# A change to a kernel

A Trainium2 kernel in raw Bass for eight cores. Each change is traced through the code before it is run; then its result is given, and at the end why.

## The inputs

From the reference program:

~~~python
kernel_name = 'mk_seq_postln_d1_jaxref_1024_a810b8'
def setup_inputs(seed: int = 0):
    np.random.seed(seed)
    _w = jnp.asarray
    def _L0_attn_setup():
        import jax, jax.numpy as jnp
        import numpy as np
        D_MODEL = 1024
        NUM_HEADS = 16
        B, S = (1, 4096)
        key = jax.random.key(seed)
        kx, kq, kk, kv, ko = jax.random.split(key, 5)
        std = (1.0 / D_MODEL) ** 0.5
        def trunc(k):
            return std * jax.random.truncated_normal(k, -3.0, 3.0, (D_MODEL, D_MODEL), dtype=jnp.float32)
        return {'x': jax.random.normal(kx, (B, S, D_MODEL), dtype=jnp.float32), 'W_Q': trunc(kq), 'W_K': trunc(kk), 'W_V': trunc(kv), 'W_O': trunc(ko)}
    _L0_attn_in = _L0_attn_setup()
    def _L0_ffn_setup():
        import jax, jax.numpy as jnp
        import numpy as np
        DIM = 1024
        HID = 2816
        E = 8
        TOP_K = 2
        EPS = 1e-06
        def _rmsnorm(x, w):
            var = jnp.mean(jnp.square(x), axis=-1, keepdims=True)
            return x * jax.lax.rsqrt(var + EPS) * w
        key = jax.random.key(seed)
        ks = jax.random.split(key, 5)
        x = jax.random.normal(ks[0], (4, 2048, DIM), dtype=jnp.float32)
        norm_weight = jnp.ones((DIM,), dtype=jnp.float32)
        router_weight = jax.random.normal(ks[1], (E, DIM), dtype=jnp.float32) * 0.02
        gate_up_weight = jax.random.normal(ks[2], (E, 2 * HID, DIM), dtype=jnp.float32) * (0.02 / np.sqrt(E))
        down_weight = jax.random.normal(ks[3], (E, DIM, HID), dtype=jnp.float32) * (0.02 / np.sqrt(E))
        residual_alpha = jnp.float32(1.0)
        return {'x': x, 'norm_weight': norm_weight, 'router_weight': router_weight, 'gate_up_weight': gate_up_weight, 'down_weight': down_weight, 'residual_alpha': residual_alpha}
    _L0_ffn_in = _L0_ffn_setup()
    _d = {
        "L0_attn_x": _L0_attn_in["x"],
        "L0_attn_W_Q": _L0_attn_in["W_Q"],
        "L0_attn_W_K": _L0_attn_in["W_K"],
        "L0_attn_W_V": _L0_attn_in["W_V"],
        "L0_attn_W_O": _L0_attn_in["W_O"],
        "L0_ffn_norm_weight": _L0_ffn_in["norm_weight"],
        "L0_ffn_router_weight": _L0_ffn_in["router_weight"],
        "L0_ffn_gate_up_weight": _L0_ffn_in["gate_up_weight"],
        "L0_ffn_down_weight": _L0_ffn_in["down_weight"],
        "L0_ffn_residual_alpha": _L0_ffn_in["residual_alpha"],
    }
    _x0 = _d["L0_attn_x"]
    _d["L0_attn_x"] = jax.random.normal(jax.random.fold_in(jax.random.key(seed), 1), (4, 4096, 1024), dtype=_x0.dtype)
    del _x0
    return _d
~~~

## The kernel

This version passes the check below. Parts that the changes do not touch are left out, as marked.

~~~python
import numpy as np
import concourse.bass as bass
import concourse.mybir as mybir
from concourse.bass_utils import run_bass_kernel_spmd
F32 = mybir.dt.float32
BF16 = mybir.dt.bfloat16
I32 = mybir.dt.int32
AF = mybir.ActivationFunctionType
ALU = mybir.AluOpType
AX = mybir.AxisListType
D = 1024
S = 4096
B = 4
HID = 2816
E = 8
TOK = 2048
HC = HID // 128
NT = TOK // 128
# ... lines 19 to 23 left out
STEPS = [(s, k, p) for s in range(4) for k, p in enumerate(steps_of(s))]
NST = len(STEPS)
S0 = [sum(len(steps_of(x)) for x in range(s)) for s in range(5)]
NPAIR = 8
# ... lines 28 to 31 left out
LAST_TILES = [[], [0, 1], [2, 3, 4, 5], [6, 7, 8, 9, 10, 11]]
PARTS = {"K": 4, "Q": 4, "V": 4, "W": 4}
def tile_units(tt):
    out = [("W", 0, 2 * tt), ("T", 0, 2 * (tt - 2)), ("W", 0, 2 * tt + 1), ("T", 0, 2 * (tt - 2) + 1), ("L", 0, tt - 3)]
# ... lines 36 to 42 stand in the diff
            out.append((w[0], j + 1, 8 * (j % 2) + int(w[1:]) if w[0] == "V" else int(w[1:])))
    return out
def plan():
    at = [[] for _ in range(NPAIR * NST)]
    for j in range(NPAIR):
        for s in range(4):
            parts = [(u, q) for u in slot_units(j, s) for q in range(PARTS.get(u[0], 1))]
            steps = list(range(3 if j < NPAIR - 1 else 5, S0[s + 1] - S0[s]))
            for x, p in enumerate(parts):
                at[j * NST + S0[s] + steps[x * len(steps) // len(parts)]].append(p)
    return at
UNITS_AT = plan()
# ... lines 55 to 67 stand in the diff
        out.append(("K", 0, hw))
        if hw % 2 == 0:
            out.append(("Q", 0, hw // 2))
        out += [("V", 0, 2 * hw), ("V", 0, 2 * hw + 1), ("R", 0, hw)]
        if hw % 2 == 0:
            out.append(("R", 0, 8 + hw // 2))
    return out + [("B", 0, 0)]
UNO = {}
UEND = []
for u_ in first_units():
    UNO[u_] = len(UNO)
NFIRST = len(UNO)
for j_ in range(NPAIR):
    for s_, k_, _ in STEPS:
        for u_ in ended_at(j_ * NST + S0[s_] + k_):
            UNO[u_] = len(UNO)
# ... lines 84 to 90 stand in the diff
ROWNO = {u: i for i, u in enumerate(ROWS)}
def token_index(half):
    return np.concatenate([np.arange(128) + 128 * (8 * w + 2 * i + half) for w in range(4) for i in range(4)])
NBIG, NSML = 8, 7
ORDER = [0] + [t for i in range(NSML) for t in (i + 1, NBIG + i)]
# ... lines 96 to 109 stand in the diff
    xo = nc.dram_tensor("xo", [TOK, D], F32, kind="ExternalInput").ap()
    wqk = nc.dram_tensor("wqk", [8 * 128, 2 * D], F32, kind="ExternalInput").ap()
    wv = nc.dram_tensor("wv", [4 * 128, 8 * 256], F32, kind="ExternalInput").ap()
    wo = nc.dram_tensor("wo", [128, 8 * D], F32, kind="ExternalInput").ap()
    am = nc.dram_tensor("am", [128, 256], F32, kind="ExternalInput").ap()
    rtt = nc.dram_tensor("rtt", [128, 8 * E], F32, kind="ExternalInput").ap()
    nwt = nc.dram_tensor("nwt", [128, 8], F32, kind="ExternalInput").ap()
    idn = nc.dram_tensor("idn", [128, 128], F32, kind="ExternalInput").ap()
    blk = nc.dram_tensor("blk", [128, 2], F32, kind="ExternalInput").ap()
    nwb = nc.dram_tensor("nwb", [128, D], F32, kind="ExternalInput").ap()
    alb = nc.dram_tensor("alb", [128, 1], F32, kind="ExternalInput").ap()
    wgu = nc.dram_tensor("wgu", [E * HID, 2 * D], F32, kind="ExternalInput").ap()
    wdn = nc.dram_tensor("wdn", [E * HID, D], F32, kind="ExternalInput").ap()
# ... lines 123 to 129 stand in the diff
    out = nc.dram_tensor("out", [TOK, D], F32, kind="ExternalOutput").ap()
    cur = [(nc.sbuf_base + 63) // 64 * 64]
    def place(name, shape, dt):
        off = (cur[0] + 63) // 64 * 64
        cur[0] = off + int(np.prod(shape[1:])) * (2 if dt == BF16 else 4)
        assert cur[0] <= nc.sbuf_top, name
        return nc.alloc_sbuf_tensor_at(name, shape, dt, offset=off).ap()
    def place_at(name, shape, dt, off):
        assert off + int(np.prod(shape[1:])) * (2 if dt == BF16 else 4) <= nc.sbuf_top, name
        return nc.alloc_sbuf_tensor_at(name, shape, dt, offset=off).ap()
    smalls = place("smalls", [128, 8], F32)
    stat = place("stat", [128, 10 * NT], F32)
    lgs = place("lgs", [128, NT * E], F32)
    cs = place("cs", [128, NCST], F32)
    trib = place("trib", [128, 256], BF16)
# ... lines 145 to 150 stand in the diff
    idb = place("idb", [128, 128], BF16)
    widxs = place("widxs", [128, 15 * NSTG], I32)
    zt = place("zt", [128, 256], BF16)
    cw1 = place("cw1", [128, NT], F32)
    cw2 = place("cw2", [128, NT], F32)
# ... lines 156 to 172 left out
    oW = (cur[0] + 63) // 64 * 64
# ... lines 174 to 176 left out
    oL = (cur[0] + 63) // 64 * 64
    num = place("num", [128, 512], F32)
    den = place("den", [128, 512], F32)
    endA = cur[0]
    cur[0] = oY
    wob = place("wob", [128, 8 * D], BF16)
    xh = [place(f"xh{i}", [128, D], F32) for i in range(8)]
    xot = [place(f"xot{i}", [128, D], F32) for i in range(2)]
    nwsb = place("nwsb", [128, D], F32)
# ... lines 186 to 192 stand in the diff
    xt = [place(f"xt{i}", [128, 8 * 512], BF16) for i in range(2)]
    hid = place("hid", [128, HC * 512], BF16)
    oG = (cur[0] + 63) // 64 * 64
    gu = [place(f"gu{i}", [128, 2 * D], BF16) for i in range(RG)]
    wd = [place(f"wd{i}", [128, D], BF16) for i in range(RW)]
# ... lines 198 to 204 stand in the diff
    zb = [place_at(f"zb{i}", [128, D], F32, oG + 4096 * (9 + i)) for i in range(3)]
    sqd = place_at("sqd", [128, D], F32, oG + 4096 * 12)
    outsb = [place_at(f"outsb{i}", [128, D], F32, oG + 4096 * (13 + i)) for i in range(2)]
    sc = [nc.alloc_psum_tensor(f"sc{i}", [128, 1024], F32).ap() for i in range(2)]
    pa = [nc.alloc_psum_tensor(f"pa{i}", [128, 1024], F32).ap() for i in range(2)]
    pb = [t[:, h * 512:(h + 1) * 512] for t in sc + pa for h in range(2)]
# ... lines 211 to 214 left out
    def sem(name):
        return nc.alloc_semaphore(name=name)
    l_x = [sem(f"l_x{i}") for i in range(8)]
# ... lines 218 to 225 left out
    l_al = sem("l_al")
# ... lines 227 to 229 left out
    l_zero = sem("l_zero")
    l_tri = sem("l_tri")
    l_xres = sem("l_xres")
    l_sc = sem("l_sc")
    l_stg = sem("l_stg")
    l_idb = sem("l_idb")
    l_row = [sem(f"l_row{i}") for i in range(4)]
    l_gu = [sem(f"l_gu{i}") for i in range(RG)]
# ... lines 238 to 245 left out
    p_pv = sem("p_pv")
    p_rank = sem("p_rank")
    p_tr = sem("p_tr")
# ... lines 249 to 259 left out
    a_ue = sem("a_ue")
# ... lines 261 to 264 left out
    v_u1 = sem("v_u1")
# ... lines 266 to 274 left out
    v_xh = sem("v_xh")
    v_ntok = sem("v_ntok")
    v_res = sem("v_res")
# ... lines 278 to 283 stand in the diff
    v_ev = sem("v_ev")
    v_z = sem("v_z")
    v_mean = sem("v_mean")
    v_rstd = sem("v_rstd")
    v_step = sem("v_step")
# ... lines 289 to 301 left out
    def tensor_program(e):
# ... lines 303 to 305 left out
        def unit_part(slot, key, q):
# ... lines 307 to 309 left out
            if q == 0:
                if u >= 2:
                    e.wait_ge(v_u1, u - 1)
                if slot >= 1:
                    e.wait_ge(v_num, 2 * slot)
            if kind == "K" or kind == "Q":
                hw = i if kind == "K" else 2 * i
                c0 = D if kind == "K" else 0
                if q == 0:
                    e.wait_ge(l_wqk[j % 2], 16 * (j // 2 + 1))
                    e.wait_ge(l_x[hw], 16)
# ... lines 321 to 323 left out
            elif kind == "V":
                g = j // 2 if j == 0 else (j + 1) // 2
                if q == 0:
                    e.wait_ge(l_wv[g % 2], 16 * (g // 2 + 1))
                    e.wait_ge(l_x[i // 2], 16)
# ... lines 329 to 342 left out
            elif kind == "T":
                tt, half = i // 2, i % 2
                if i == 0:
                    e.wait_ge(l_idn, 16)
                e.wait_ge(v_xh, tt + 1)
# ... lines 348 to 353 stand in the diff
                    m = e.matmul(o[:, 0:E], xhT[i % 2][:, dc * 128:(dc + 1) * 128], wrt[:, dc * E:(dc + 1) * E],
                                 start=(dc == 0), stop=(dc == 7))
            else:
# ... lines 357 to 366 left out
        def scores(n):
# ... lines 368 to 371 left out
            if i == 0:
                e.wait_ge(v_u1, max(UNO[("K", j, 7)], UNO[("Q", j, 3)]) + 1)
# ... lines 374 to 379 left out
        def values(n):
# ... lines 381 to 386 left out
            if k == 0:
                e.wait_ge(v_u1, UEND[slot - 1] if slot > 0 else NFIRST)
# ... lines 389 to 396 left out
            m.then_inc(p_pv, 1)
        e.wait_ge(v_const, 1)
        for key in first_units():
            unit(-1, key)
        scores(0)
        for n in range(NQK):
# ... lines 403 to 406 left out
            for key, q in UNITS_AT[n]:
                unit_part(4 * j + s, key, q)
            if n > 0:
                values(n - 1)
# ... lines 411 to 422 stand in the diff
                e.wait_ge(v_xt, r)
# ... lines 424 to 430 stand in the diff
        dn = 0
        for i, (base, n) in enumerate(TILES):
            x = xt[i % 2]
            e.wait_ge(v_xt, ROWS0[i + 1])
            for hc in range(HC):
                g = HC * i + hc
                e.wait_ge(l_gu[g % RG], 16 * (g // RG + 1))
# ... lines 438 to 464 left out
    def scalar_program(e):
        def bound(j):
# ... lines 467 to 470 left out
            e.activation(b[:, 2:3], b[:, 1:2], AF.Exp, scale=0.5).then_inc(a_bd, 1)
        def denominator(slot):
# ... lines 473 to 475 left out
            e.activation(den[:, :], den[:, :], AF.Exp, scale=-1.0).then_inc(a_rl, 1)
        def moments(tt):
            e.wait_ge(v_z1, tt + 1)
            if tt >= 1:
                e.wait_ge(a_ssq, tt)
            e.activation(sqd1[:, :], xh[tt % 8][:, :], AF.Square, bias=col(nmean, tt), accum_out=col(ssq, tt)).then_inc(a_ssq, 1)
            e.wait_ge(a_ssq, tt + 1)
            e.activation(col(lnv, tt), col(ssq, tt), AF.Ln, scale=1.0 / D, bias=smalls[:, 0:1]).then_inc(a_lnv, 1)
            e.wait_ge(a_lnv, 2 * tt + 1)
            e.activation(col(rstd, tt), col(lnv, tt), AF.Exp, scale=-0.5).then_inc(a_rstd, 1)
        def normed_moments(tt):
            e.wait_ge(v_var, tt + 1)
# ... lines 488 to 493 stand in the diff
            s, k, parts = STEPS[i]
            w = sum(p[2] for p in parts)
            e.wait_ge(p_qk, n + 1)
            if n >= 3:
                e.wait_ge(p_pv, n - 2)
            if i == 0:
                e.wait_ge(v_bound, j + 1)
            e.activation(pt[n % 3].rearrange("p (h q) -> p h q", h=2)[:, :, 0:w],
                         sc[n % 2].rearrange("p (h q) -> p h q", h=2)[:, :, 0:w], AF.Exp, scale=0.125,
                         bias=bnd[j % 2][:, 3:4]).then_inc(a_exp, 1)
            if k == 3 and n > 3:
# ... lines 505 to 510 stand in the diff
                normed_moments(LN_AT[n - 2])
        if NQK in LN_AT:
            moments(LN_AT[NQK])
        denominator(4 * NPAIR - 1)
# ... lines 515 to 526 stand in the diff
                e.wait_ge(p_g, g + 1)
                if g >= 2:
                    e.wait_ge(v_hid, g - 1)
                e.activation(sil[g % 2][:, 0:nn], pb[g % 2][:, 0:nn], AF.Silu).then_inc(a_sil, 1)
        for tt in range(NT):
# ... lines 532 to 534 left out
            e.activation(sqd[:, :], zb[tt % 3][:, :], AF.Square, bias=rs[0][:, 2 * (tt % 3):2 * (tt % 3) + 1],
                         accum_out=rs[1][:, tt % 3:tt % 3 + 1]).then_inc(a_var, 1)
# ... lines 537 to 541 left out
            e.activation(rs[3][:, tt % 3:tt % 3 + 1], rs[2][:, tt % 3:tt % 3 + 1], AF.Exp, scale=-0.5).then_inc(a_rstd, 1)
# ... lines 543 to 545 left out
            e.activation(outsb[tt % 2][:, :], zb[tt % 3][:, :], AF.Identity, scale=rs[3][:, tt % 3:tt % 3 + 1],
                         bias=rs[4][:, tt % 3:tt % 3 + 1]).then_inc(a_out, 1)
    def vector_program(e):
        steps = [0]
        def step(op):
# ... lines 551 to 556 stand in the diff
        e.memset(smalls[:, 2:3], 1e-12)
        e.memset(smalls[:, 3:4], 2.5e-6)
        for i in range(2):
            e.memset(vv[i].rearrange("p (c w) -> p c w", w=192)[:, :, 64:128], 1.0)
        e.memset(zt[:, :], 0.0)
        e.engine_nop().then_inc(v_const, 1)
        def unit(slot, key):
# ... lines 564 to 567 left out
            if kind == "K":
                if j >= 2:
                    e.wait_ge(p_qk, (j - 1) * NST)
                e.tensor_copy(kT[j % 2][:, i * 512:(i + 1) * 512], o[:, :]).then_inc(v_u1, 1)
            elif kind == "Q":
                if j >= 2:
                    e.wait_ge(p_qk, (j - 1) * NST)
                e.tensor_copy(qT[j % 2][:, i * 512:(i + 1) * 512], o[:, :]).then_inc(v_u1, 1)
            elif kind == "V":
                g = j // 2 if j == 0 else (j + 1) // 2
                if g >= 2:
                    e.wait_ge(p_pv, 2 * (g - 1) * NST)
                e.tensor_copy(vv[g % 2][:, 2 * i * 384:(2 * i + 2) * 384].rearrange("p (c a w) -> p c a w", c=4, a=3)[:, :, 0:3:2, :],
                              o.rearrange("p (c a w) -> p c a w", c=4, a=2)).then_inc(v_u1, 1)
            elif kind == "R":
                if i == 0 and j > 0:
                    e.wait_ge(p_u1, UNO[("B", j - 1, 0)] + 1)
                e.tensor_reduce(kqm[:, i:i + 1], o[0:2, :], axis=AX.X, op=ALU.max).then_inc(v_u1, 1)
                if (kind, i) == LAST_ROW[j > 0]:
                    e.wait_ge(v_u1, u + 1)
# ... lines 588 to 590 left out
                    e.tensor_scalar(kqm[:, 14:16], cs[0:2, C_ID2:C_ID2 + 2], kqm[:, 12:13], None, ALU.mult).then_inc(v_dg, 1)
            elif kind == "B":
                if j >= 2:
                    e.wait_ge(a_exp, (j - 1) * NST)
                e.tensor_reduce(bnd[j % 2][:, 0:1], o[:, 0:2], axis=AX.X, op=ALU.max).then_inc(v_u1, 1)
                e.engine_nop().then_inc(v_bm, 1)
            elif kind == "T":
                tt, half = i // 2, i % 2
# ... lines 599 to 604 stand in the diff
            else:
                tt, half = i // 2, i % 2
                if half == 0:
                    e.wait_ge(l_xo[tt % 2], 16 * (tt // 2 + 1))
                    if tt >= 8:
                        e.wait_ge(l_xres, 16 * (tt - 7))
                        e.wait_ge(p_u1, UNO[("T", 0, 2 * (tt - 8) + 1)] + 1)
                e.scalar_tensor_tensor(xh[tt % 8][:, half * 512:half * 512 + 512], o[:, :], 1.0,
                                       xot[tt % 2][:, half * 512:half * 512 + 512], ALU.mult, ALU.add,
                                       accum_out=col(sA if half == 0 else sB, tt)).then_inc(v_u1, 1)
                if half == 1:
# ... lines 616 to 621 stand in the diff
        def sums_out(slot):
            e.wait_ge(p_pv, slot // 4 * NST + S0[slot % 4 + 1])
            e.tensor_copy(den[0:64, :], pa[slot % 2][64:128, 0:512]).then_inc(v_den, 1)
# ... lines 625 to 628 left out
        def weighted(slot):
# ... lines 630 to 632 left out
            e.tensor_tensor(y_sb[:, j * TOK + s * 512:j * TOK + (s + 1) * 512], num[:, :], den[:, :], ALU.mult).then_inc(v_y, 1)
        def normed(tt):
            e.wait_ge(a_rstd, 2 * tt + 1)
            e.tensor_scalar(col(msq, tt), col(ssq, tt), col(rstd, tt), col(rstd, tt), ALU.mult, ALU.mult).then_inc(v_var, 1)
            e.tensor_scalar(xh[tt % 8][:, :], xh[tt % 8][:, :], col(nmean, tt), col(rstd, tt), ALU.add, ALU.mult).then_inc(v_xh, 1)
        def expert_rows(tt):
            e.wait_ge(a_rstd, 2 * tt + 2)
            e.wait_ge(v_xh, tt + 1)
            e.scalar_tensor_tensor(ntok[:, tt * D:(tt + 1) * D], xh[tt % 8][:, :], col(r2s, tt), nwsb[:, :],
                                   ALU.mult, ALU.mult).then_inc(v_ntok, 1)
        e.wait_ge(l_cst, 16)
        for key in first_units():
# ... lines 645 to 647 left out
        for n in range(NQK):
# ... lines 649 to 651 left out
            for x, (c, q0, w, c0) in enumerate(parts):
                if k >= 8 * s:
# ... lines 654 to 656 left out
                    e.tensor_tensor(p3, p3, amb[:, m0:m0 + 128].unsqueeze(1).to_broadcast([128, 2, 128]), ALU.mult).then_inc(v_msk, 1)
# ... lines 658 to 667 left out
            if j == NPAIR - 1 and s == 0 and k == 3:
                e.wait_ge(l_nw, 16)
                e.wait_ge(l_rt, 32)
                for dc in range(8):
                    e.tensor_scalar(wrt[:, dc * E:(dc + 1) * E], wrt[:, dc * E:(dc + 1) * E], nwtb[:, dc:dc + 1], None, ALU.mult)
            if n - 1 in LN_AT:
# ... lines 674 to 679 stand in the diff
            if n + 1 >= NQK:
                normed(LN_AT[n])
        weighted(4 * NPAIR - 1)
        for n in LN_AT:
            if n + 3 >= NQK:
                expert_rows(LN_AT[n])
        for key in TAIL:
# ... lines 687 to 741 stand in the diff
        low = cs[:, C_LOW:C_LOW + 64].rearrange("p (a b) -> p a b", a=E)
        step(e.tensor_scalar(full, cnt, 512.0, None, ALU.is_ge))
        for k in (1024.0, 1536.0, 2048.0):
            step(e.scalar_tensor_tensor(full, cnt, k, full, ALU.is_ge, ALU.add))
        step(e.scalar_tensor_tensor(rem, full, -512.0, cnt, ALU.mult, ALU.add))
        step(e.scalar_tensor_tensor(key, rem, 8.0, cs[:, C_TIE:C_TIE + E], ALU.mult, ALU.add))
        step(e.tensor_tensor(sq8, key.unsqueeze(1).to_broadcast([128, E, E]), key.unsqueeze(2).to_broadcast([128, E, E]), ALU.is_gt))
        step(e.tensor_reduce(tmp, sq8, axis=AX.X, op=ALU.add))
# ... lines 750 to 758 left out
        step(e.tensor_reduce(cum, sq8, axis=AX.X, op=ALU.add))
        tex = rs[11][:, 8:8 + 15]
# ... lines 761 to 767 left out
        step(e.tensor_reduce(cum, sq8, axis=AX.X, op=ALU.add))
        step(e.tensor_tensor(rw[7][:, 64:120].rearrange("p (a b) -> p a b", a=7), cum.unsqueeze(1).to_broadcast([128, 7, E]),
                             cs[:, C_THR:C_THR + 7].unsqueeze(2).to_broadcast([128, 7, E]), ALU.is_le))
        step(e.tensor_reduce(tex[:, 8:15], rw[7][:, 64:120].rearrange("p (a b) -> p a b", a=7), axis=AX.X, op=ALU.add))
        step(e.tensor_scalar(tex[:, 8:15], tex[:, 8:15], 7.0, None, ALU.min))
        step(e.scalar_tensor_tensor(widxs.rearrange("p (a b) -> p a b", a=15), tex.unsqueeze(2).to_broadcast([128, 15, NSTG]), float(NSTG * 128),
# ... lines 774 to 779 stand in the diff
        step(e.tensor_tensor(dif, tmp, key, ALU.subtract))
        slot = rw[7]
        step(e.tensor_tensor(t3(slot), t3(rank), over_t(lim), ALU.is_ge))
        step(e.tensor_tensor(t3(slot), t3(slot), over_t(dif), ALU.mult))
        step(e.tensor_tensor(t3(slot), t3(slot), over_t(key), ALU.add))
# ... lines 785 to 790 left out
        e.tensor_copy(pos2[:, :], rs[1][:, 0:NT]).then_inc(v_pos, 1)
        def turned_out(i, tq):
            n = TILES[i][1]
            e.wait_ge(p_tr, ROWS0[i] + tq + 1)
            if i >= 2:
                e.wait_ge(p_u, HC * (i - 1))
            e.tensor_copy(xt[i % 2][:, 0:8 * n].rearrange("p (c t) -> p c t", c=8)[:, :, tq * 128:(tq + 1) * 128],
                          turned.rearrange("p (c t) -> p c t", c=8)).then_inc(v_xt, 1)
        for tq in range(4):
            turned_out(0, tq)
        dn = 0
        for i, (base, n) in enumerate(TILES):
            for hc in range(HC):
# ... lines 804 to 806 left out
                if i > 0 and hc == 0:
                    e.wait_ge(p_d, 2 * ROWS0[i])
                e.tensor_mul(hid[:, hc * 512:hc * 512 + n], sil[g % 2][:, 0:n], pb[2 + g % 2][:, 0:n]).then_inc(v_hid, 1)
                if i + 1 < len(TILES) and hc in TURN_AT[0:TILES[i + 1][1] // 128]:
                    turned_out(i + 1, TURN_AT.index(hc))
            for tq in range(n // 128):
                for half in range(2):
# ... lines 814 to 817 left out
                    e.tensor_copy(ev[r % NEV][:, half * 512:half * 512 + 512], pb[4 + dn % 3][:, :]).then_inc(v_ev, 1)
                    dn += 1
        def shift(tt):
            k = tt % 3
            e.wait_ge(a_rstd, 2 * NT + tt + 1)
            e.tensor_tensor(rs[4][:, k:k + 1], rs[0][:, 2 * k:2 * k + 1], rs[3][:, k:k + 1], ALU.mult).then_inc(v_rstd, 1)
        for tt in range(NT):
# ... lines 825 to 834 left out
            e.tensor_scalar(rs[0][:, 2 * k:2 * k + 1], rs[5][:, k:k + 1], -1.0 / D, None, ALU.mult).then_inc(v_mean, 1)
# ... lines 836 to 838 left out
    def gpsimd_program(e):
# ... lines 840 to 843 left out
        def load_x(hw):
            e.dma_start(out=xsb[:, hw * 4096:(hw + 1) * 4096], in_=xw[hw * 128:(hw + 1) * 128, :]).then_inc(l_x[hw], 16)
# ... lines 846 to 860 left out
        e.dma_start(out=trib[:, :], in_=tri[:, :]).then_inc(l_tri, 16)
# ... lines 862 to 864 left out
        def square(key):
# ... lines 866 to 868 left out
            e.wait_ge(v_u1, src + 1)
            if r >= 2:
                e.wait_ge(p_u1, UNO[ROWS[r - 2]] + 1)
            t = kT[j % 2][:, i * 512:(i + 1) * 512] if i < 8 else qT[j % 2][:, (i - 8) * 512:(i - 7) * 512]
            e.tensor_tensor(sq[r % 2][:, :], t, t, ALU.mult).then_inc(g_sq, 1)
        for key in ROWS[0:12]:
            square(key)
        staged = 0
        for n in range(NQK):
            j, i = n // NST, n % NST
            s, k, _ = STEPS[i]
            if n == (NPAIR - 1) * NST:
                e.wait_ge(p_u1, UNO[("K", 7, 7)] + 1)
                e.wait_ge(p_u1, UNO[("Q", 7, 3)] + 1)
                e.dma_start(out=wob.rearrange("p (c n) -> p c n", c=8), in_=wo.rearrange("p (c n) -> p c n", c=8)).then_inc(l_wot, 16)
            while staged < min((n + 1) * 2 * E * NSTG // (NQK - 24), 2 * E * NSTG):
                if n > 0:
                    e.wait_ge(p_pv, n)
                stage(staged)
                staged += 1
            for kind, jn, i in ended_at(n):
                if kind == "K" or kind == "Q":
                    square(("R", jn, i if kind == "K" else 8 + i))
                if (kind, i) == ("Q", 3) and jn <= NPAIR - 2:
                    load_wqk(jn + 1)
# ... lines 894 to 899 stand in the diff
            i, hc = g // HC, g % HC
            if hc in STG:
                k = NSTG * ORDER[i] + STG.index(hc)
                return staged, widxs[:, k:k + 1]
            k = HC * ORDER[i] + hc
            return table, widx[:, k:k + 1]
        def load_gu(g):
            if g >= RG:
                e.wait_ge(p_u, g - RG + 1)
            table, rows = rows_of(g, wgu, wgub)
            e.indirect_dma_start(out=gu[g % RG][:, :], out_offset=None, in_=table,
                                 in_offset=bass.IndirectOffsetOnAxis(ap=rows, axis=0)).then_inc(l_gu[g % RG], 16)
        def load_wd(w):
            if w >= RW:
                i = (w - RW) // HC
                e.wait_ge(p_d, 2 * ROWS0[i + 1])
# ... lines 916 to 932 stand in the diff
                w += 1
# ... lines 934 to 939 stand in the diff
            if tt >= 3:
                e.wait_ge(v_z, tt - 2)
            e.indirect_dma_start(out=y1[tt % 3][:, :], out_offset=None, in_=ys,
                                 in_offset=bass.IndirectOffsetOnAxis(ap=pos1[:, tt:tt + 1], axis=0)).then_inc(l_y1[tt % 3], 16)
            e.indirect_dma_start(out=y2[tt % 3][:, :], out_offset=None, in_=ys,
                                 in_offset=bass.IndirectOffsetOnAxis(ap=pos2[:, tt:tt + 1], axis=0)).then_inc(l_y2[tt % 3], 16)
# ... lines 946 to 957 stand in the diff
        e.dma_start(out=ident[:, :], in_=idn[:, :]).then_inc(l_idn, 16)
        for i in range(2):
            e.dma_start(out=xot[i][:, :], in_=xo[i * 128:(i + 1) * 128, :]).then_inc(l_xo[i], 16)
        for tt in range(NT):
            if tt + 2 < NT:
                e.wait_ge(v_z1, tt + 1)
# ... lines 964 to 983 stand in the diff
                e.dma_start(out=ys[base + tq * 128:base + (tq + 1) * 128, :], in_=ev[r % NEV][:, :]).then_inc(l_ys[r % NEV], 16)
        e.wait_ge(p_u, HC * len(TILES))
        for tt in range(NT + 2):
            if tt < NT:
# ... lines 988 to 1013 left out
def kernel(L0_attn_x, L0_attn_W_Q, L0_attn_W_K, L0_attn_W_V, L0_attn_W_O,
# ... lines 1015 to 1029 left out
    wdn = np.ascontiguousarray(np.asarray(L0_ffn_down_weight, np.float32).transpose(0, 2, 1)).reshape(E * HID, D)
    cst = np.zeros((128, NCST), np.float32)
    cst[:, C_IOTA:C_IOTA + E] = np.arange(E)
    cst[:, C_TIE:C_TIE + E] = np.arange(E)[::-1]
    cst[:, C_THR:C_THR + 8] = np.arange(8)
# ... lines 1035 to 1040 stand in the diff
    in_maps = []
    for c in range(8):
        b, half = c // 2, c % 2
        own = token_index(half)
        order = np.concatenate([own.reshape(4, 512), token_index(1 - half).reshape(4, 512)], axis=1).reshape(8, 512)
# ... lines 1046 to 1057 left out
~~~

## The check

Each version is built for the chip and then run in the instruction-level simulator with its race detector on. The run must end, and the outputs must be finite and agree with the reference within bounds. A version can fail by a data race, a semaphore race, a deadlock, NaN or inf, wrong values, a read of memory that it has not written, or a refusal by the build. The simulator fills memory that was never written with NaN and refuses most reads of bytes that still belong to an earlier tile. The race detector takes semaphore waits and drains, with what follows from them, as order. Queue order serves between TensorE's matmuls and transposes, except in the row-tile case below; on another engine it does not order a compute instruction's write after an earlier compute instruction's read, whatever the distance. It also counts as data races, when nothing orders them, two engines on one PSUM bank and 32-partition quadrant, reads included; two matmuls from different row tiles of one tiling mode into one bank and quadrant; and two Pool instructions in which different Q7 cores both read or both write the same 16 partitions, the cores being counted from each operand's start partition. A wait on an engine's compute instruction covers its earlier compute instructions. Most reads of SBUF or PSUM bytes last written under another tensor's name are refused, padding included.

## Change 1, to the kernel above

~~~diff
--- before.py
+++ after.py
@@ -36,7 +36,7 @@
     return [u for u in out if u[2] >= 0]
 def slot_units(j, s):
     if j == NPAIR - 1:
-        return [u for tt in LAST_TILES[s] for u in tile_units(tt)]
+        return [u for tt in LAST_TILES[s] for u in tile_units(tt) + ([("M", 0, 0)] if tt == 8 else [])]
     out = []
     for w in PAIR_UNITS[s].split():
         if w[0] != "V" or j < NPAIR - 2:
@@ -55,13 +55,19 @@
 def ended_at(n):
     return [u for u, q in UNITS_AT[n] if q == PARTS.get(u[0], 1) - 1]
 LN_AT = {n + 1: u[2] // 2 for n in range(NPAIR * NST) for u in ended_at(n) if u[0] == "W" and u[2] % 2 == 1}
+TOP_AT = max(n for n in range(NPAIR * NST) if ("L", 0, 3) in ended_at(n)) + 1
 TAIL = []
 for tt_ in range(12, 16):
     for u_ in tile_units(tt_):
+        if tt_ == 14 and u_[0] == "L":
+            TAIL.append(("A", 0, 1))
         TAIL.append(u_)
         if u_ == ("W", 0, 2 * tt_) and tt_ > 12:
             TAIL.append(("N", 0, tt_ - 1))
-TAIL += [("T", 0, 28), ("N", 0, 15), ("T", 0, 29), ("L", 0, 13), ("T", 0, 30), ("T", 0, 31), ("L", 0, 14), ("L", 0, 15)]
+        if tt_ == 15 and u_ == ("W", 0, 30):
+            TAIL.append(("M", 0, 1))
+TAIL += [("T", 0, 28), ("N", 0, 15), ("T", 0, 29), ("L", 0, 13), ("A", 0, 2), ("T", 0, 30), ("T", 0, 31), ("L", 0, 14), ("M", 0, 2),
+         ("L", 0, 15), ("A", 0, 3), ("M", 0, 3)]
 def first_units():
     out = []
     for hw in range(8):
@@ -84,7 +90,7 @@
         if k_ == S0[s_ + 1] - S0[s_] - 1:
             UEND.append(len(UNO))
 for u_ in TAIL:
-    if u_[0] != "N":
+    if u_[0] not in "NA":
         UNO[u_] = len(UNO)
 NUNIT = len(UNO)
 ROWS = [u for u in UNO if u[0] == "R"]
@@ -96,14 +102,14 @@
 TILES = [(512 * t, 512) if t < NBIG else (512 * NBIG + 256 * (t - NBIG), 256) for t in ORDER]
 SLOTS = 512 * NBIG + 256 * NSML
 ROWS0 = [sum(n // 128 for _, n in TILES[:i]) for i in range(len(TILES) + 1)]
-RG = 18
+RG = 16
 RW = 28
 NEV = 3
 TURN_AT = [6, 10, 14, 18]
 STG = [hc for hc in range(HC) if hc not in (1, 5, 9, 13, 16, 20)]
 NSTG = len(STG)
-C_IOTA, C_TIE, C_THR, C_HC, C_LOW, C_ID2 = 0, 8, 16, 32, 54, 118
-NCST = 120
+C_IOTA, C_TIE, C_THR, C_HC, C_LOW, C_ID2, C_QP = 0, 8, 16, 32, 54, 118, 120
+NCST = 124
 def build_nc():
     nc = bass.Bass("TRN2", target_bir_lowering=False)
     xw = nc.dram_tensor("xw", [8 * 128, 8 * 512], F32, kind="ExternalInput").ap()
@@ -123,7 +129,7 @@
     cst = nc.dram_tensor("cst", [128, NCST], F32, kind="ExternalInput").ap()
     tri = nc.dram_tensor("tri", [128, 256], F32, kind="ExternalInput").ap()
     xres = nc.dram_tensor("xres", [TOK, D], F32, kind="Internal").ap()
-    xs = nc.dram_tensor("xs", [SLOTS, D], BF16, kind="Internal").ap()
+    xs = nc.dram_tensor("xs", [E * TOK, D], BF16, kind="Internal").ap()
     wgub = nc.dram_tensor("wgub", [E * NSTG * 128, 2 * D], BF16, kind="Internal").ap()
     wdnb = nc.dram_tensor("wdnb", [E * NSTG * 128, D], BF16, kind="Internal").ap()
     ys = nc.dram_tensor("ys", [SLOTS, D], F32, kind="Internal").ap()
@@ -145,6 +151,9 @@
     alsb = place("alsb", [128, 1], F32)
     mbf = place("mbf", [128, NT * E], BF16)
     rs = [place(f"rs{i}", [128, 64], F32) for i in range(12)]
+    xpos1 = place("xpos1", [128, NT], I32)
+    xpos2 = place("xpos2", [128, NT], I32)
+    xidx = place("xidx", [128, 46], I32)
     pos1 = place("pos1", [128, NT], I32)
     pos2 = place("pos2", [128, NT], I32)
     widx = place("widx", [128, 15 * HC], I32)
@@ -186,7 +195,7 @@
     ident = place("ident", [128, 128], F32)
     assert cur[0] <= oY + 8 * 4096 * 2
     ntok = place_at("ntok", [128, NT * D], BF16, oK)
-    rw = [place_at(f"rw{i}", [128, NT * E], F32, oL + 512 * i) for i in range(8)]
+    rw = [place_at(f"rw{i}", [128, NT * E], F32, oW + 8192 + 512 * i) for i in range(8)]
     xhT = [place_at(f"xhT{i}", [128, D], F32, oW + 4096 * i) for i in range(2)]
     sqd1 = place_at("sqd1", [128, D], BF16, oW + 16384)
     cur[0] = oY
@@ -198,7 +207,7 @@
     ev = [place(f"ev{i}", [128, D], F32) for i in range(NEV)]
     sil = [place(f"sil{i}", [128, 512], F32) for i in range(2)]
     xrow = [place(f"xrow{i}", [128, D], BF16) for i in range(4)]
-    assert cur[0] <= oL
+    assert cur[0] <= oW + 8192
     y1 = [place_at(f"y1_{i}", [128, D], F32, oG + 4096 * i) for i in range(3)]
     y2 = [place_at(f"y2_{i}", [128, D], F32, oG + 4096 * (3 + i)) for i in range(3)]
     xr = [place_at(f"xr{i}", [128, D], F32, oG + 4096 * (6 + i)) for i in range(3)]
@@ -278,6 +287,8 @@
     v_lg = sem("v_lg")
     v_m = sem("v_m")
     v_idx = sem("v_idx")
+    v_xp = sem("v_xp")
+    v_xi = sem("v_xi")
     v_pos = sem("v_pos")
     v_xt = sem("v_xt")
     v_hid = sem("v_hid")
@@ -348,6 +359,12 @@
                 for b in range(4):
                     m = e.transpose(o[:, b * 128:(b + 1) * 128],
                                     xh[tt % 8][:, half * 512 + b * 128:half * 512 + (b + 1) * 128], ident[:, :])
+            elif kind == "M":
+                if i == 0:
+                    e.wait_ge(l_tri, 16)
+                e.wait_ge(v_m, i + 1)
+                e.matmul(o[:, 0:32], trib[:, 0:128], mbf[:, i * 32:i * 32 + 32], start=True, stop=True)
+                m = e.matmul(o[:, 32:64], trib[:, 128:256], mbf[:, i * 32:i * 32 + 32], start=True, stop=True)
             elif kind == "L":
                 e.wait_ge(v_u1, UNO[("T", 0, 2 * i + 1)] + 1)
                 for dc in range(8):
@@ -411,12 +428,8 @@
         values(NQK - 1)
         e.wait_ge(a_exp, NQK)
         for key in TAIL:
-            if key[0] != "N":
+            if key[0] not in "NA":
                 unit(32, key)
-        e.wait_ge(l_tri, 16)
-        e.wait_ge(v_m, 1)
-        e.matmul(pb[4][:, 0:128], trib[:, 0:128], mbf[:, :], start=True, stop=True).then_inc(p_rank, 1)
-        e.matmul(pb[5][:, 0:128], trib[:, 128:256], mbf[:, :], start=True, stop=True).then_inc(p_rank, 1)
         def turn(r):
             e.wait_ge(l_row[r % 4], 16 * (r // 4 + 1))
             if r > 0:
@@ -424,7 +437,7 @@
             for dc in range(8):
                 m = e.transpose(turned[:, dc * 128:(dc + 1) * 128], xrow[r % 4][:, dc * 128:(dc + 1) * 128], idb[:, :])
             m.then_inc(p_tr, 1)
-        e.wait_ge(v_pos, 1)
+        e.wait_ge(v_u1, NUNIT)
         e.wait_ge(l_idb, 16)
         for r in range(ROWS0[1]):
             turn(r)
@@ -488,6 +501,9 @@
             e.activation(col(lnm, tt), col(msq, tt), AF.Ln, scale=1.0 / D, bias=smalls[:, 1:2]).then_inc(a_lnv, 1)
             e.wait_ge(a_lnv, 2 * tt + 2)
             e.activation(col(r2s, tt), col(lnm, tt), AF.Exp, scale=-0.5).then_inc(a_rstd, 1)
+        def exponentials(g):
+            e.wait_ge(v_lg, g + 1)
+            e.activation(rw[1][:, g * 32:g * 32 + 32], rw[0][:, g * 32:g * 32 + 32], AF.Exp).then_inc(a_ue, 1)
         bound(0)
         for n in range(NQK):
             j, i = n // NST, n % NST
@@ -505,6 +521,8 @@
                 denominator(4 * j + s - 1)
             if (s, k) == (3, 22) and j < NPAIR - 1:
                 bound(j + 1)
+            if n == TOP_AT:
+                exponentials(0)
             if n in LN_AT:
                 moments(LN_AT[n])
             if n - 2 in LN_AT:
@@ -515,12 +533,14 @@
         for n in LN_AT:
             if n + 2 >= NQK:
                 normed_moments(LN_AT[n])
-        for tt in range(12, 16):
-            moments(tt)
-            normed_moments(tt)
+        for key in TAIL:
+            if key[0] == "A":
+                exponentials(key[2])
+            elif key[0] == "W" and key[2] % 2 == 1:
+                moments(key[2] // 2)
+            elif key[0] == "N":
+                normed_moments(key[2])
         n = 2 * NT
-        e.wait_ge(v_lg, 1)
-        e.activation(rw[1][:, :], rw[0][:, :], AF.Exp).then_inc(a_ue, 1)
         for i, (base, nn) in enumerate(TILES):
             for hc in range(HC):
                 g = HC * i + hc
@@ -551,6 +571,12 @@
             steps[0] += 1
             op.then_inc(v_step, 1)
             e.wait_ge(v_step, steps[0])
+        def t3(a):
+            return a.rearrange("p (t e) -> p t e", e=E)
+        iota = cs[:, C_IOTA:C_IOTA + E]
+        rank, mk1, mk2 = rw[0], rw[4], rw[5]
+        cnt = rs[11][:, 40:40 + E]
+        e.memset(rs[11][:, :], 0.0)
         e.memset(ones2[:, :], 1.0)
         e.memset(smalls[:, 0:1], 1e-5)
         e.memset(smalls[:, 1:2], 1e-6)
@@ -599,6 +625,23 @@
                 if tt >= 2:
                     e.wait_ge(p_u1, UNO[("L", 0, tt - 2)] + 1)
                 e.tensor_copy(xhT[tt % 2][:, half * 512:half * 512 + 512], o[:, :]).then_inc(v_u1, 1)
+            elif kind == "M":
+                for t in range(4):
+                    e.tensor_tensor(rank[:, (4 * i + t) * E:(4 * i + t + 1) * E], o[:, t * E:(t + 1) * E], cnt, ALU.add)
+                    m = e.tensor_tensor(cnt, cnt, o[:, 32 + t * E:32 + (t + 1) * E], ALU.add)
+                    if t < 3:
+                        step(m)
+                m.then_inc(v_u1, 1)
+                e.wait_ge(v_u1, u + 1)
+                a = slice(32 * i, 32 * i + 32)
+                step(e.scalar_tensor_tensor(t3(rw[7][:, a]), iota.unsqueeze(1).to_broadcast([128, 4, E]), float(TOK), t3(rank[:, a]),
+                                            ALU.mult, ALU.add))
+                step(e.tensor_tensor(rw[1][:, a], rw[7][:, a], rw[4][:, a], ALU.mult))
+                step(e.tensor_tensor(rw[2][:, a], rw[7][:, a], rw[5][:, a], ALU.mult))
+                step(e.tensor_reduce(rs[6][:, 4 * i:4 * i + 4], t3(rw[1][:, a]), axis=AX.X, op=ALU.add))
+                step(e.tensor_reduce(rs[7][:, 4 * i:4 * i + 4], t3(rw[2][:, a]), axis=AX.X, op=ALU.add))
+                step(e.tensor_copy(xpos1[:, 4 * i:4 * i + 4], rs[6][:, 4 * i:4 * i + 4]))
+                e.tensor_copy(xpos2[:, 4 * i:4 * i + 4], rs[7][:, 4 * i:4 * i + 4]).then_inc(v_xp, 1)
             elif kind == "L":
                 e.wait_ge(a_rstd, 2 * i + 2)
                 e.tensor_scalar(lgs[:, i * E:(i + 1) * E], o[:, 0:E], col(r2s, i), None, ALU.mult).then_inc(v_u1, 1)
@@ -616,6 +659,29 @@
                     e.wait_ge(v_u1, u + 1)
                     step(e.tensor_scalar(col(nmean, tt), col(sA, tt), col(sB, tt), -1.0 / D, ALU.add, ALU.mult))
                     e.engine_nop().then_inc(v_z1, 1)
+        def top_two(g):
+            def over4(a):
+                return a.unsqueeze(2).to_broadcast([128, 4, E])
+            a, t = slice(32 * g, 32 * g + 32), slice(4 * g, 4 * g + 4)
+            lg, sh, u, eq, cand, mk1, mk2, pp2 = [x[:, a] for x in (lgs, rw[0], rw[1], rw[2], rw[3], rw[4], rw[5], rw[6])]
+            iota4 = iota.unsqueeze(1).to_broadcast([128, 4, E])
+            c = [rs[x][:, t] for x in range(4)]
+            e.wait_ge(v_u1, UNO[("L", 0, 4 * g + 3)] + 1)
+            step(e.tensor_reduce(c[0], t3(lg), axis=AX.X, op=ALU.max))
+            e.tensor_tensor(t3(sh), t3(lg), over4(c[0]), ALU.subtract).then_inc(v_lg, 1)
+            e.wait_ge(a_ue, g + 1)
+            step(e.tensor_reduce(c[0], t3(u), axis=AX.X, op=ALU.max))
+            step(e.tensor_tensor(t3(eq), t3(u), over4(c[0]), ALU.is_equal))
+            step(e.scalar_tensor_tensor(t3(cand), t3(eq), -1000.0, iota4, ALU.mult, ALU.add))
+            step(e.tensor_reduce(c[1], t3(cand), axis=AX.X, op=ALU.min))
+            step(e.tensor_tensor(t3(mk1), t3(cand), over4(c[1]), ALU.is_equal))
+            step(e.scalar_tensor_tensor(pp2, mk1, -2.0, u, ALU.mult, ALU.add))
+            step(e.tensor_reduce(c[2], t3(pp2), axis=AX.X, op=ALU.max))
+            step(e.tensor_tensor(t3(eq), t3(pp2), over4(c[2]), ALU.is_equal))
+            step(e.scalar_tensor_tensor(t3(cand), t3(eq), -1000.0, iota4, ALU.mult, ALU.add))
+            step(e.tensor_reduce(c[3], t3(cand), axis=AX.X, op=ALU.min))
+            step(e.tensor_tensor(t3(mk2), t3(cand), over4(c[3]), ALU.is_equal))
+            e.tensor_tensor(mbf[:, a], mk1, mk2, ALU.add).then_inc(v_m, 1)
         def minus_bound(j):
             e.wait_ge(a_bd, j + 1)
             e.tensor_scalar(bnd[j % 2][:, 3:4], bnd[j % 2][:, 2:3], -0.125, SHIFT, ALU.mult, ALU.add).then_inc(v_bound, 1)
@@ -674,6 +740,8 @@
                 normed(LN_AT[n - 1])
             if n - 3 in LN_AT:
                 expert_rows(LN_AT[n - 3])
+            if n == TOP_AT:
+                top_two(0)
         sums_out(4 * NPAIR - 1)
         values_out(4 * NPAIR - 1)
         for n in LN_AT:
@@ -687,55 +755,17 @@
             if key[0] == "N":
                 normed(key[2])
                 expert_rows(key[2])
+            elif key[0] == "A":
+                top_two(key[2])
             else:
                 unit(32, key)
         e.wait_ge(v_u1, NUNIT)
-        e.wait_ge(l_al, 16)
-        step(e.tensor_scalar(alsb[:, :], alsb[:, :], -0.5, 2.0, ALU.max, ALU.min))
-        step(e.tensor_scalar_mul(alsb[:, :], alsb[:, :], 0.5))
-        def t3(a):
-            return a.rearrange("p (t e) -> p t e", e=E)
         def over_e(a):
             return a.unsqueeze(2).to_broadcast([128, NT, E])
         def over_t(a):
             return a.unsqueeze(1).to_broadcast([128, NT, E])
-        iota = cs[:, C_IOTA:C_IOTA + E]
-        c16 = [rs[i][:, 0:NT] for i in range(8)]
-        step(e.tensor_reduce(c16[0], t3(lgs), axis=AX.X, op=ALU.max))
-        e.tensor_tensor(t3(rw[0]), t3(lgs), over_e(c16[0]), ALU.subtract).then_inc(v_lg, 1)
-        u, eq, cand, mk1, mk2, pp2 = rw[1], rw[2], rw[3], rw[4], rw[5], rw[6]
-        e.wait_ge(a_ue, 1)
-        step(e.tensor_reduce(c16[0], t3(u), axis=AX.X, op=ALU.max))
-        step(e.tensor_tensor(t3(eq), t3(u), over_e(c16[0]), ALU.is_equal))
-        step(e.scalar_tensor_tensor(t3(cand), t3(eq), -1000.0, over_t(iota), ALU.mult, ALU.add))
-        step(e.tensor_reduce(c16[1], t3(cand), axis=AX.X, op=ALU.min))
-        step(e.tensor_tensor(t3(mk1), t3(cand), over_e(c16[1]), ALU.is_equal))
-        step(e.scalar_tensor_tensor(pp2[:, :], mk1[:, :], -2.0, u[:, :], ALU.mult, ALU.add))
-        step(e.tensor_reduce(c16[2], t3(pp2), axis=AX.X, op=ALU.max))
-        step(e.tensor_tensor(t3(eq), t3(pp2), over_e(c16[2]), ALU.is_equal))
-        step(e.scalar_tensor_tensor(t3(cand), t3(eq), -1000.0, over_t(iota), ALU.mult, ALU.add))
-        step(e.tensor_reduce(c16[3], t3(cand), axis=AX.X, op=ALU.min))
-        step(e.tensor_tensor(t3(mk2), t3(cand), over_e(c16[3]), ALU.is_equal))
-        e.tensor_tensor(mbf[:, :], mk1[:, :], mk2[:, :], ALU.add).then_inc(v_m, 1)
-        step(e.tensor_tensor(c16[4], c16[0], c16[2], ALU.add))
-        step(e.reciprocal(c16[5], c16[4]))
-        step(e.tensor_scalar(c16[5], c16[5], alsb[:, 0:1], None, ALU.mult))
-        step(e.tensor_tensor(cw1[:, :], c16[0], c16[5], ALU.mult))
-        step(e.tensor_tensor(cw2[:, :], c16[2], c16[5], ALU.mult))
-        rank, tot, sa, sb = rw[0], rw[2], rw[3], rw[6]
-        e.wait_ge(p_rank, 2)
-        step(e.tensor_copy(rank[:, :], pb[4][:, 0:128]))
-        step(e.tensor_copy(tot[:, :], pb[5][:, 0:128]))
-        cur_, nxt = tot, sa
-        for d in (1, 2, 4, 8):
-            e.tensor_copy(nxt[:, 0:d * E], cur_[:, 0:d * E])
-            step(e.tensor_tensor(nxt[:, d * E:], cur_[:, d * E:], cur_[:, 0:(NT - d) * E], ALU.add))
-            cur_, nxt = nxt, (sb if nxt is sa else sa)
-        step(e.tensor_tensor(rank[:, :], rank[:, :], cur_[:, :], ALU.add))
-        step(e.tensor_tensor(rank[:, :], rank[:, :], tot[:, :], ALU.subtract))
-        cnt = cur_[:, (NT - 1) * E:NT * E]
         def s8(i):
-            return rs[i][:, 0:E]
+            return rs[i][:, 16:16 + E]
         full, rem, key, tmp, give, cf, sm, cum = [s8(i) for i in range(8)]
         lim, dif = s8(8), s8(9)
         sq8 = rs[10][:, 0:64].rearrange("p (a b) -> p a b", a=E)
@@ -774,6 +804,46 @@
                                     cs[:, C_HC:C_HC + NSTG].unsqueeze(1).to_broadcast([128, 15, NSTG]), ALU.mult, ALU.add))
         e.scalar_tensor_tensor(widx.rearrange("p (a b) -> p a b", a=15), tex.unsqueeze(2).to_broadcast([128, 15, HC]), float(HID),
                                cs[:, C_HC:C_HC + HC].unsqueeze(1).to_broadcast([128, 15, HC]), ALU.mult, ALU.add).then_inc(v_idx, 1)
+        tb, ts = tex[:, 0:8], tex[:, 8:15]
+        one = rw[7][:, 0:120].rearrange("p (a b) -> p a b", a=15)
+        sel = rw[1][:, 0:120].rearrange("p (a b) -> p a b", a=15)
+        fst, hi, rb = rs[8][:, 24:39], rs[9][:, 24:39], rs[9][:, 40:55]
+        step(e.tensor_tensor(sel[:, 0:8, :], tmp.unsqueeze(1).to_broadcast([128, 8, E]),
+                             cs[:, C_THR:C_THR + 8].unsqueeze(2).to_broadcast([128, 8, E]), ALU.is_le))
+        step(e.tensor_tensor(sel[:, 0:8, :], sel[:, 0:8, :], tmp.unsqueeze(1).to_broadcast([128, 8, E]), ALU.mult))
+        step(e.tensor_tensor(tmp, cum, sm, ALU.subtract))
+        step(e.tensor_tensor(sel[:, 8:15, :], tmp.unsqueeze(1).to_broadcast([128, 7, E]),
+                             cs[:, C_THR:C_THR + 7].unsqueeze(2).to_broadcast([128, 7, E]), ALU.is_le))
+        step(e.tensor_tensor(sel[:, 8:15, :], sel[:, 8:15, :], tmp.unsqueeze(1).to_broadcast([128, 7, E]), ALU.mult))
+        step(e.tensor_reduce(fst, sel, axis=AX.X, op=ALU.max))
+        step(e.tensor_tensor(one, tex.unsqueeze(2).to_broadcast([128, 15, E]), iota.unsqueeze(1).to_broadcast([128, 15, E]), ALU.is_equal))
+        step(e.tensor_tensor(sel, one, cnt.unsqueeze(1).to_broadcast([128, 15, E]), ALU.mult))
+        step(e.tensor_reduce(hi, sel, axis=AX.X, op=ALU.add))
+        step(e.tensor_scalar(hi, hi, -1.0, 0.0, ALU.add, ALU.max))
+        step(e.scalar_tensor_tensor(hi, tex, float(TOK), hi, ALU.mult, ALU.add))
+        step(e.tensor_tensor(sel[:, 8:15, :], one[:, 8:15, :], lim.unsqueeze(1).to_broadcast([128, 7, E]), ALU.mult))
+        step(e.tensor_reduce(rb[:, 8:15], sel[:, 8:15, :], axis=AX.X, op=ALU.add))
+        step(e.tensor_tensor(fst[:, 0:8], cs[:, C_THR:C_THR + 8], fst[:, 0:8], ALU.subtract))
+        step(e.tensor_tensor(fst[:, 8:15], cs[:, C_THR:C_THR + 7], fst[:, 8:15], ALU.subtract))
+        step(e.tensor_scalar(rb[:, 0:8], fst[:, 0:8], 512.0, None, ALU.mult))
+        step(e.scalar_tensor_tensor(rb[:, 8:15], fst[:, 8:15], 256.0, rb[:, 8:15], ALU.mult, ALU.add))
+        step(e.scalar_tensor_tensor(rb, tex, float(TOK), rb, ALU.mult, ALU.add))
+        rows = rw[2][:, 0:46]
+        for t0, nt, nq in ((0, 8, 4), (8, 7, 2)):
+            x3 = rows[:, 4 * t0:4 * t0 + nt * nq].rearrange("p (a b) -> p a b", a=nt)
+            step(e.tensor_tensor(x3, rb[:, t0:t0 + nt].unsqueeze(2).to_broadcast([128, nt, nq]),
+                                 cs[:, C_QP:C_QP + nq].unsqueeze(1).to_broadcast([128, nt, nq]), ALU.add))
+            step(e.tensor_tensor(x3, x3, hi[:, t0:t0 + nt].unsqueeze(2).to_broadcast([128, nt, nq]), ALU.min))
+        e.tensor_copy(xidx[:, :], rows).then_inc(v_xi, 1)
+        c16 = [rs[i][:, 0:NT] for i in range(8)]
+        step(e.tensor_tensor(c16[4], c16[0], c16[2], ALU.add))
+        step(e.reciprocal(c16[5], c16[4]))
+        e.wait_ge(l_al, 16)
+        step(e.tensor_scalar(alsb[:, :], alsb[:, :], -0.5, 2.0, ALU.max, ALU.min))
+        step(e.tensor_scalar_mul(alsb[:, :], alsb[:, :], 0.5))
+        step(e.tensor_scalar(c16[5], c16[5], alsb[:, 0:1], None, ALU.mult))
+        step(e.tensor_tensor(cw1[:, :], c16[0], c16[5], ALU.mult))
+        step(e.tensor_tensor(cw2[:, :], c16[2], c16[5], ALU.mult))
         step(e.tensor_tensor(tmp, cum, sm, ALU.subtract))
         step(e.tensor_scalar(tmp, tmp, 256.0, 512.0 * NBIG, ALU.mult, ALU.add))
         step(e.tensor_tensor(tmp, tmp, lim, ALU.subtract))
@@ -894,6 +964,13 @@
                     if jn % 2 == 0 and jn + 2 <= 6:
                         e.wait_ge(p_u1, UNO[("V", jn - 2, 15)] + 1)
                         load_wv(jn // 2 + 1)
+        e.wait_ge(l_zero, 16 * E)
+        for tt in range(NT):
+            if tt % 4 == 0:
+                e.wait_ge(v_xp, tt // 4 + 1)
+            for xpos in (xpos1, xpos2):
+                e.indirect_dma_start(out=xs, out_offset=bass.IndirectOffsetOnAxis(ap=xpos[:, tt:tt + 1], axis=0),
+                                     in_=ntok[:, tt * D:(tt + 1) * D], in_offset=None).then_inc(l_sc, 16)
         e.wait_ge(v_idx, 1)
         e.wait_ge(l_xres, 16 * NT)
         def rows_of(g, table, staged):
@@ -916,17 +993,24 @@
             table, rows = rows_of(w, wdn, wdnb)
             e.indirect_dma_start(out=wd[w % RW][:, :], out_offset=None, in_=table,
                                  in_offset=bass.IndirectOffsetOnAxis(ap=rows, axis=0)).then_inc(l_wd[w % RW], 16)
-        e.wait_ge(v_pos, 1)
-        e.wait_ge(l_zero, 16)
-        for tt in range(NT):
-            for pos in (pos1, pos2):
-                e.indirect_dma_start(out=xs, out_offset=bass.IndirectOffsetOnAxis(ap=pos[:, tt:tt + 1], axis=0),
-                                     in_=ntok[:, tt * D:(tt + 1) * D], in_offset=None).then_inc(l_sc, 16)
-        e.wait_ge(l_sc, 16 * 2 * NT)
+        def load_rows(i):
+            for tq in range(TILES[i][1] // 128):
+                r = ROWS0[i] + tq
+                if r >= 4:
+                    e.wait_ge(p_tr, r - 3)
+                k = (4 * ORDER[i] if ORDER[i] < NBIG else 4 * NBIG + 2 * (ORDER[i] - NBIG)) + tq
+                e.indirect_dma_start(out=xrow[r % 4][:, :], out_offset=None, in_=xs,
+                                     in_offset=bass.IndirectOffsetOnAxis(ap=xidx[:, k:k + 1], axis=0)).then_inc(l_row[r % 4], 16)
         e.wait_ge(l_stg, 16 * 2 * E * NSTG)
         NG = HC * len(TILES)
         w = 0
         for g in range(NG):
+            if g == 4:
+                e.wait_ge(l_sc, 16 * 2 * NT)
+                e.wait_ge(v_xi, 1)
+                load_rows(0)
+            if g % HC == 16 and g // HC + 1 < len(TILES):
+                load_rows(g // HC + 1)
             load_gu(g)
             while w < NG and w <= g - HC // 2:
                 load_wd(w)
@@ -934,6 +1018,7 @@
         while w < NG:
             load_wd(w)
             w += 1
+        e.wait_ge(v_pos, 1)
         for k in range(NEV):
             e.wait_ge(l_ys[k], 16 * len(range(k, ROWS0[-1], NEV)))
         for tt in range(NT):
@@ -946,12 +1031,13 @@
     def sync_program(e):
         e.dma_start(out=cs[:, :], in_=cst[:, :]).then_inc(l_cst, 16)
         e.wait_ge(v_const, 1)
-        e.wait_ge(l_x[7], 16)
-        e.dma_start(out=xs.rearrange("(p r) (a b) -> p (r a) b", p=128, b=256),
-                    in_=zt.unsqueeze(1).to_broadcast([128, SLOTS // 128 * 4, 256])).then_inc(l_zero, 16)
         e.dma_start(out=alsb[:, :], in_=alb[:, :]).then_inc(l_al, 16)
         e.dma_start(out=wrt[:, :], in_=rtt[:, :]).then_inc(l_rt, 16)
         e.dma_start(out=nwtb[:, :], in_=nwt[:, :]).then_inc(l_rt, 16)
+        for x in range(E):
+            e.wait_ge(p_pv, (x + 1) * 56)
+            e.dma_start(out=xs[x * TOK:(x + 1) * TOK, :].rearrange("(p r) (a b) -> p (r a) b", p=128, b=256),
+                        in_=zt.unsqueeze(1).to_broadcast([128, TOK // 128 * 4, 256])).then_inc(l_zero, 16)
         e.wait_ge(p_u1, UNO[("K", 7, 7)] + 1)
         e.wait_ge(p_u1, UNO[("Q", 7, 3)] + 1)
         e.dma_start(out=nwsb[:, :], in_=nwb[:, :]).then_inc(l_nw, 16)
@@ -964,20 +1050,7 @@
                 e.dma_start(out=xot[tt % 2][:, :], in_=xo[(tt + 2) * 128:(tt + 3) * 128, :]).then_inc(l_xo[tt % 2], 16)
             e.wait_ge(v_xh, tt + 1)
             e.dma_start(out=xres[tt * 128:(tt + 1) * 128, :], in_=xh[tt % 8][:, :]).then_inc(l_xres, 16)
-        def load_rows(i):
-            base, n = TILES[i]
-            for tq in range(n // 128):
-                r = ROWS0[i] + tq
-                if r >= 4:
-                    e.wait_ge(p_tr, r - 3)
-                e.dma_start(out=xrow[r % 4][:, :], in_=xs[base + tq * 128:base + (tq + 1) * 128, :]).then_inc(l_row[r % 4], 16)
-        e.wait_ge(l_sc, 16 * 2 * NT)
-        e.wait_ge(l_xres, 16 * NT)
-        load_rows(0)
-        load_rows(1)
         for i, (base, n) in enumerate(TILES):
-            if i + 2 < len(TILES):
-                load_rows(i + 2)
             for tq in range(n // 128):
                 r = ROWS0[i] + tq
                 e.wait_ge(v_ev, 2 * (r + 1))
@@ -1035,6 +1108,7 @@
     cst[:, C_HC:C_HC + HC] = np.arange(HC) * 128 + np.arange(128)[:, None]
     cst[:, C_LOW:C_LOW + 64] = np.tril(np.ones((E, E))).reshape(1, 64)
     cst[0:2, C_ID2:C_ID2 + 2] = np.eye(2)
+    cst[:, C_QP:C_QP + 4] = np.arange(4) * 128 + np.arange(128)[:, None]
     tri = np.concatenate([np.triu(np.ones((128, 128), np.float32), 1), np.ones((128, 128), np.float32)], axis=1)
     causal = np.triu(np.ones((128, 128), np.float32))
     nc = build_nc()
~~~

### Trace

1. Hunks in order.
- `slot_units`, `TOP_AT`, `TAIL`: new unit "M" (rank matmuls for four token tiles) and tail marker "A" (top-two). Of `TAIL`, only W/T/L/M enter `UNO`.
- `RG` 18 to 16; `cst` gains `C_QP`; `xs` becomes `[E * TOK, D]`.
- New I32 tiles `xpos1`, `xpos2`, `xidx`. `rw` moves to `oW + 8192`; the phase-two limit moves to `oW + 8192`.
- New semaphores `v_xp`, `v_xi`.
- Tensor program: "M" branch in a unit PSUM buffer; the old rank matmuls into `pb[4]`, `pb[5]` go; wait `v_pos` becomes `v_u1 >= NUNIT`.
- Scalar program: `exponentials(g)`, TAIL-ordered moments.
- Vector program: `cnt` in `rs[11][:, 40:48]`, "M" evacuation, `top_two(g)`, tile row indices, weights moved later.
- Pool program: scatter by `xpos`, `load_rows` by gather, at g = 4 and hc = 16.
- Sync program: eight zero fills; row loads removed.
- Host: `C_QP` values.

2. Placement of M0. It needs `v_m >= 1`, which the last op of `top_two(0)` raises. That runs on VectorE at the end of iteration `TOP_AT`, one after the step that ends L3. L3 is the last unit of tile 6; M0 follows tile 8. Between them lie tiles 7 and 8, each with 4+1+4+1+1 = 11 parts. Slot 3 has 6 × 11 + 1 = 67 parts, so 22 parts are about a third of the slot's steps. Can VectorE reach unit M0 before `top_two(0)`? Not unless those 22 parts fall within two successive steps, and the planner spreads parts evenly over the steps. ScalarE's `exponentials(0)` stands at the same n and waits on `v_lg >= 1`. No cycle shows here.

3. In the tail: A1 before L11 (tt = 14), then M1 after W30 of tile 15; A2 after L13, M2 after L14; A3 after L15, M3. `top_two(1)` needs L7, `top_two(2)` needs L11, `top_two(3)` needs L15, all issued earlier. `exponentials(1..3)` follow the same order on ScalarE. M waits `v_m >= i + 1`, met by A(i) before it. ScalarE's moments for tt follow W(2tt+1), and N markers follow moments. This closes.

4. M on TensorE: two matmuls with `start=True`, into `o[:, 0:32]` and `o[:, 32:64]` of one bank. Does the second wipe the first? The Trainium skill's PSUM page says `first_mm` clears the written bits of the bank but leaves the data, and neither group accumulates further. Operands: `trib` bf16 and `mbf` bf16, K = 128, M = 128, N = 32. Legal.

5. M on VectorE, i = 0, by hand. Per t the lines are:
`e.tensor_tensor(rank[:, (4 * i + t) * E:(4 * i + t + 1) * E], o[:, t * E:(t + 1) * E], cnt, ALU.add)`
`m = e.tensor_tensor(cnt, cnt, o[:, 32 + t * E:32 + (t + 1) * E], ALU.add)`
`if t < 3: step(m)`.
At t = 0 the first op reads `cnt` = `rs[11][:, 40:48]` and writes `rank[:, 0:8]`. It carries no increment. The second op reads and writes the same `cnt`. Each takes one PSUM input, so operands are legal. The arithmetic in program order is right: rank gets the running count, then the count grows by the tile total.

6. Is the read of `cnt` in the first op ordered before the write in the second? Between them stands no `step`, no wait and no drain. Both are VectorE instructions. The check says that queue order on an engine other than TensorE does not order a write after an earlier read. `step(m)` waits only after m has been issued; it orders t = 1 behind t = 0, and not the two ops of t = 0 against each other. The last trip, t = 3, has the same pair, with `m.then_inc(v_u1, 1)` and a wait afterwards. No other engine stands between them either. So the rank add's read of `cnt` and the in-place write of `cnt` overlap unordered, sixteen times in the run (four M units of four tiles). That is a data race on SBUF bytes, on every schedule.

7. Does the earlier version contain an identical pattern that would show the detector tolerating it? In the removed scan, `e.tensor_copy(nxt[:, 0:d * E], ...)` is unwaited before its partner, but the two write disjoint columns and neither writes what the other reads. Other chains use `step` at each write. Nothing printed contradicts step 6.

8. `top_two`: `sh` is written with `v_lg`; the wait on `a_ue` follows ScalarE's wait on `v_lg`, so the rewrite of `c[0]` is ordered. The mask op raises `v_m`, which M's matmul waits for, and VectorE waits for that matmul before rewriting `rw[0]`, `rw[1]`, `rw[2]`. Closed. `memset(rs[11])` is covered through `v_const`, waited for by TensorE before any unit.

9. `rs` columns: `s8` now uses 16:24, `c16` 0:16, `fst`/`hi` 24:39, `rb` 40:55, `tex` `rs[11][:, 8:23]`, `cnt` 40:48. No collision. Rows clipped to `hi` stay inside the expert's 2048 rows; xs is zero-filled before the scatter through `l_zero >= 16 * E`, so no NaN arises there.

10. Pool: `load_gu(0..3)` now precede the `l_sc` wait. `gu[3]` ends at `oY` + 16384 + 22528 + 16384 = `oY` + 55296, inside the 65536 bytes bounded by `assert cur[0] <= oY + 8 * 4096 * 2`; where `oK` lies is left out. `load_rows(i+1)` at hc 16 needs `p_tr >= r - 3`, at most `ROWS0[i+1]`, which TensorE turns before or during tile i - 1. No hang shows. Phase-two end: 16384 + 22528 + 65536 + 57344 + 12288 + 4096 + 8192 = 186368 bytes past `oY`; `oW` is not printed.

11. Weighing: placement, ranks, columns and row gathers hold as far as printed. The one fault that the lines establish is step 6's unwaited write of `cnt` after its read; it occurs first at M0, in the last pair, ahead of anything in the expert phase. The forecast is a data race reported between the two VectorE adds.

Verdict before the run: it fails with a data race (chance of passing: 12 in 100).

### Result

The version passed the check.

## Why change 1 passed

A near version failed with a data race:

~~~text
RaceCondition: Single-core race (core 0)
READ(lgs_45) without proper synchronization with prior op WRITE(lgs_45) which is DVE instruction #793, but this READ is only synchronized with DVE instructions through #791.
Prior Instruction I-5118 : DVE TensorScalarPtr out=[dt.float32@lgs_45_set+24:[[128, 128], [1, 8]]] in=[dt.float32@pa0_set+512:[[1024, 128], [1, 8]], dt.float32@stat_44_set+131:[[160, 128], [1, 1]]] op0=AluOpType.mult reverse0=False op1=AluOpType.bypass reverse1=False apply_transpose=False is_tensor_scalar_addr=False is_scalar_tensor_tensor=False is_tensor_tensor_scan=False negate_second_output=False  update:S[v_u1]++1
[cut]
~~~

From that version to this one (the hunks that bear on the fault; 3 others are left out):

~~~diff
--- before.py
+++ after.py
@@ -666,4 +667,5 @@
             iota4 = iota.unsqueeze(1).to_broadcast([128, 4, E])
             c = [rs[x][:, t] for x in range(4)]
+            e.wait_ge(v_u1, UNO[("L", 0, 4 * g + 3)] + 1)
             step(e.tensor_reduce(c[0], t3(lg), axis=AX.X, op=ALU.max))
             e.tensor_tensor(t3(sh), t3(lg), over4(c[0]), ALU.subtract).then_inc(v_lg, 1)
~~~

The likeliest break is `top_two(g)`'s first read, `step(e.tensor_reduce(c[0], t3(lg), axis=AX.X, op=ALU.max))`. Its input is columns of `lgs` written by VectorE's "L" units with `.then_inc(v_u1, 1)`. The version holds because `e.wait_ge(v_u1, UNO[("L", 0, 4 * g + 3)] + 1)` stands before the read; a wait on a compute instruction covers the engine's earlier compute instructions.

The near version lacks that line. Its message names a write of `lgs` at +24, eight elements wide: tile 3, so L3, the last input of `top_two(0)`. The READ was covered only through DVE #791, while the write is #793. The message is cut before the reader, but in the printed code only `top_two(0)` reads those columns, and its second read, the subtraction, stands behind the reduce's `step`; the reader is therefore this reduce. The deciding rule is in the message and also on the Trainium skill's VectorE page: program order and DRAIN do not make a same-engine read-after-write safe.

The forecast pair, `rank` reading `cnt` and then the in-place `cnt` add, passed without a report. The check's stated rule would make it a race, so rule and result disagree. A possible reason is that the writer itself reads the same bytes; nothing printed confirms it. What the pair does on a chip is not run.

The trace in hindsight. Step 6 went wrong: "That is a data race on SBUF bytes, on every schedule." It applied the check's write-after-read sentence to `cnt = cnt + o`. The run reports nothing there, so the certainty was unfounded, and step 11's weighing rests on it. The passing version does contain the pair, and step 7 sought only a similar old pair, without finding one that tests the case. No printed line shows why the detector stays silent, so this could have been weighed as possible, not certain.

Step 8 skipped the first wait of `top_two`, `e.wait_ge(v_u1, UNO[("L", 0, 4 * g + 3)] + 1)`. It checked `c[0]`, `v_lg` and `a_ue`, but never asked what orders `lgs`. `TOP_AT` is one iteration after the one in which L3 ends, and in `TAIL` the marker A3 stands directly behind L15, so these reads come close behind their writes. Step 3 was sound but thin: `normed_moments` at "N" lets ScalarE reach `exponentials(1)` before it needs N14's `v_var`.

To carry over. When a reduction over finished data is moved to just behind its last producer on VectorE, look first for the wait covering that producer's own count. Treat an unwaited read followed by an in-place update of the same bytes as a possible report, not a certain one.
